# Switching block 1 to the seven-product first layer part-way through, with operand sums built in place from its conditioned input

A Trainium2 kernel in Tile, reviewed for correctness before it was run.

## The reference

~~~python
import numpy as np
import jax
import jax.numpy as jnp
def _softmax(x, axis=-1):
    return jax.nn.softmax(x, axis=axis)
def _gelu(x):
    return jax.nn.gelu(x, approximate=True)
def _silu(x):
    return jax.nn.silu(x)
def _sigmoid(x):
    return jax.nn.sigmoid(x)
def _layernorm(x, axis=-1, eps=1e-05):
    m = jnp.mean(x, axis=axis, keepdims=True)
    v = jnp.var(x, axis=axis, keepdims=True)
    return (x - m) / jnp.sqrt(v + eps)
def _scatter_add(tgt, idx, src, axis=0):
    return tgt.at[idx].add(src)
def _segment_sum(src, seg, n):
    return jax.ops.segment_sum(src, seg, n)
kernel_name = 'mk_adaln_ffn_d1_seqx_r4_644fcb'
def setup_inputs(seed: int=0):
    np.random.seed(seed)
    _w = jnp.asarray
    def _rec_inputs():
        import jax
        import jax.numpy as jnp
        _rk = jax.random.key(seed)
        x = -7.109e-05 + 0.9999 * jax.random.normal(jax.random.fold_in(_rk, 1), (128, 64, 512), jnp.float32)
        _lenS = 64 - jax.random.randint(jax.random.fold_in(_rk, 7), (128,), 0, max(1, 64 // 4) + 1, jnp.int32)
        _lenS2 = 64 - jax.random.randint(jax.random.fold_in(_rk, 8), (128,), 0, max(1, 64 // 4) + 1, jnp.int32)
        itok_B_1_198 = jax.random.randint(jax.random.fold_in(_rk, 11), (128,), 1, 199, jnp.int32)
        return (x, itok_B_1_198)
    x, itok_B_1_198 = _rec_inputs()
    def _L0_cond_setup():
        import jax, jax.numpy as jnp
        import numpy as np
        B, C, T = (128, 64, 512)
        S, D = (200, 64)
        key = jax.random.key(seed)
        k1, k2, k3 = jax.random.split(key, 3)
        x = jax.random.normal(k1, (B, C, T), dtype=jnp.float32)
        conditions = jax.random.randint(k2, (B,), 0, S, dtype=jnp.int64)
        weights = jax.random.normal(k3, (S, C, D), dtype=jnp.float32) / jnp.sqrt(jnp.float32(C))
        return {'x': x, 'conditions': conditions, 'weights': weights}
    _L0_cond_all = _L0_cond_setup()
    _L0_cond_in = {k: v for k, v in _L0_cond_all.items() if k in ('weights',)}
    del _L0_cond_all
    def _L0_ffn_setup():
        import jax, jax.numpy as jnp
        import numpy as np
        THRESHOLD = 0.05
        ACT_BITS = 4
        QMAX = 2 ** (ACT_BITS - 1) - 1
        EPS = 1e-08
        def ternarize(W, threshold):
            absW = jnp.abs(W)
            delta = threshold * jnp.max(absW)
            mask = absW > delta
            n = jnp.maximum(jnp.sum(mask), 1)
            alpha = jnp.sum(jnp.where(mask, absW, 0.0)) / n
            Wt = alpha * jnp.sign(W) * mask
            return W + jax.lax.stop_gradient(Wt - W)
        def ternary_linear(x, W, b, threshold=THRESHOLD):
            Wq = ternarize(W, threshold)
            return jnp.einsum('bsd,hd->bsh', x, Wq) + b
        def fp4_activation(x):
            scale = jnp.max(jnp.abs(x)) / QMAX + EPS
            q = jnp.clip(jnp.round(x / scale), -QMAX, QMAX) * scale
            return x + jax.lax.stop_gradient(q - x)
        key = jax.random.key(seed)
        k1, k2, k3, k4, k5 = jax.random.split(key, 5)
        B, S, D, H = (2, 1024, 512, 2048)
        x = jax.random.normal(k1, (B, S, D), dtype=jnp.float32)
        W1 = jax.random.normal(k2, (H, D), dtype=jnp.float32) * (1.0 / np.sqrt(D))
        b1 = jax.random.normal(k3, (H,), dtype=jnp.float32) * 0.02
        W2 = jax.random.normal(k4, (D, H), dtype=jnp.float32) * (1.0 / np.sqrt(H))
        b2 = jax.random.normal(k5, (D,), dtype=jnp.float32) * 0.02
        return {'x': x, 'W1': W1, 'b1': b1, 'W2': W2, 'b2': b2}
    _L0_ffn_all = _L0_ffn_setup()
    _L0_ffn_in = {k: v for k, v in _L0_ffn_all.items() if k in ('W1', 'b1', 'W2', 'b2')}
    del _L0_ffn_all
    return {'x': x, 'itok_B_1_198': itok_B_1_198, 'L0_cond_weights': _L0_cond_in['weights'], 'L0_ffn_W1': _L0_ffn_in['W1'], 'L0_ffn_b1': _L0_ffn_in['b1'], 'L0_ffn_W2': _L0_ffn_in['W2'], 'L0_ffn_b2': _L0_ffn_in['b2']}
def reference(x, itok_B_1_198, L0_cond_weights, L0_ffn_W1, L0_ffn_b1, L0_ffn_W2, L0_ffn_b2):
    import jax
    import jax.numpy as jnp
    def _L0_cond_ref(x, conditions, weights):
        import jax, jax.numpy as jnp
        import numpy as np
        B, C, T = (128, 64, 512)
        S, D = (200, 64)
        w = weights[conditions]
        return jnp.einsum('bct,bcd->bdt', x, w)
    def _L0_ffn_ref(x, W1, b1, W2, b2):
        import jax, jax.numpy as jnp
        import numpy as np
        THRESHOLD = 0.05
        ACT_BITS = 4
        QMAX = 2 ** (ACT_BITS - 1) - 1
        EPS = 1e-08
        def ternarize(W, threshold):
            absW = jnp.abs(W)
            delta = threshold * jnp.max(absW)
            mask = absW > delta
            n = jnp.maximum(jnp.sum(mask), 1)
            alpha = jnp.sum(jnp.where(mask, absW, 0.0)) / n
            Wt = alpha * jnp.sign(W) * mask
            return W + jax.lax.stop_gradient(Wt - W)
        def ternary_linear(x, W, b, threshold=THRESHOLD):
            Wq = ternarize(W, threshold)
            return jnp.einsum('bsd,hd->bsh', x, Wq) + b
        def fp4_activation(x):
            scale = jnp.max(jnp.abs(x)) / QMAX + EPS
            q = jnp.clip(jnp.round(x / scale), -QMAX, QMAX) * scale
            return x + jax.lax.stop_gradient(q - x)
        h = ternary_linear(x, W1, b1)
        h = jax.nn.gelu(h, approximate=False)
        y = ternary_linear(h, W2, b2)
        return fp4_activation(y)
    x = x + _L0_ffn_ref(_L0_cond_ref(x, itok_B_1_198, L0_cond_weights), L0_ffn_W1, L0_ffn_b1, L0_ffn_W2, L0_ffn_b2)
    return x
_drawn_inputs = setup_inputs
def setup_inputs(seed=0):
    import zlib
    import numpy as np
    out = dict(_drawn_inputs(seed))
    spreads = {}
    factors = {}
    for name, (base, spread) in spreads.items():
        noise = np.random.default_rng([zlib.crc32(name.encode()), seed]).standard_normal(out[name].shape)
        drawn = base * np.exp(spread * noise) if base else spread * noise
        out[name] = jnp.asarray(drawn.astype(out[name].dtype))
    for name, factor in factors.items():
        out[name] = (out[name] * factor).astype(out[name].dtype)
    return out
~~~

## The kernel before

This version passed the check below.

~~~python
from contextlib import ExitStack
import concourse.bass as bass
import concourse.tile as tile
from concourse import bass_isa, mybir
from concourse._compat import with_exitstack
from concourse.masks import make_identity
F32 = mybir.dt.float32
BF16 = mybir.dt.bfloat16
F32R = mybir.dt.float32r
F8 = mybir.dt.float8e4
F16 = mybir.dt.float16
I8 = mybir.dt.int8
I32 = mybir.dt.int32
AF = mybir.ActivationFunctionType
ALU = mybir.AluOpType
AX = mybir.AxisListType
PSUM = bass.MemoryType.PSUM
P = 128
THRESHOLD = 0.05
QMAX = 7.0
EPS = 1e-8
UP = 64.0
class InOrder:
    def __init__(self, tc, engine):
        self._tc, self._engine = tc, engine
    def __getattr__(self, name):
        make = getattr(self._engine, name)
        return lambda *args, **kw: self._tc.keep_in_program_order(make(*args, **kw))
@with_exitstack
def tile_cond_ternary_ffn(
    ctx: ExitStack,
    tc: tile.TileContext,
    x: bass.AP,
    conditions: bass.AP,
    weights: bass.AP,
    W1: bass.AP,
    b1: bass.AP,
    W2: bass.AP,
    b2: bass.AP,
    out: bass.AP,
):
    nc = tc.nc
    pe, act, dve, pool, sp = (
        InOrder(tc, e) for e in (nc.tensor, nc.scalar, nc.vector, nc.gpsimd, nc.sync)
    )
    B, C, T = x.shape
    S, _, D = weights.shape
    NT = T // P
    NH = W1.shape[1]
    assert 2 * C == P and 2 * D == P and C == D and W1.shape == (P, NH, NT, P)
    PAIRS = 4
    BLK = PAIRS * P
    NB = B // (2 * PAIRS)
    NG = 4
    GH = NH // NG
    WCH = GH * T
    LAG = 2
    SEVEN = range(2, NB)
    HELD = NH // 2
    LAST = 5
    KNOWN = NB - 4
    AWAY = 2
    HALF = BLK // 2
    ADDED = [3, 4, 5, 6, 7, 12, 13, 14]
    const = ctx.enter_context(tc.tile_pool(name="const", bufs=1))
    big = ctx.enter_context(tc.tile_pool(name="big", bufs=20))
    gather = ctx.enter_context(tc.tile_pool(name="gather", bufs=1))
    half = ctx.enter_context(tc.tile_pool(name="half", bufs=8))
    quarter = ctx.enter_context(tc.tile_pool(name="quarter", bufs=4))
    ps_c = ctx.enter_context(tc.tile_pool(name="ps_c", bufs=2, space=PSUM))
    ps_h = ctx.enter_context(tc.tile_pool(name="ps_h", bufs=2, space=PSUM))
    ps_y = ctx.enter_context(tc.tile_pool(name="ps_y", bufs=1, space=PSUM))
    dram = ctx.enter_context(tc.tile_pool(name="dram", bufs=1, space=bass.MemoryType.DRAM))
    y_dram = [
        dram.tile([P, PAIRS, T], F32, tag=f"y{n}", name=f"y_dram_{n}") for n in range(NB - 1)
    ]
    x_blk = x.rearrange("(n j p) c t -> n (p c) j t", j=PAIRS, p=2)
    out_blk = out.rearrange("(n j p) c t -> n (p c) j t", j=PAIRS, p=2)
    def pair_of_pairs(h):
        return slice(h * PAIRS // 2, (h + 1) * PAIRS // 2)
    def load_x(n):
        xt = big.tile([P, PAIRS, T], F32, tag="big", name=f"xt_{n}")
        for h in range(2):
            js = pair_of_pairs(h)
            sp.dma_start(out=xt[:, js, :], in_=x_blk[n][:, js, :])
        return [xt[:, pair_of_pairs(h), :] for h in range(2)]
    first = big.tile([P, 4, P], F32, tag="big", name="first")
    cond_i, cond_f, wrap = (first[:, i, : B // 2] for i in range(3))
    cond_i = cond_i.bitcast(I32)
    sp.dma_start(out=cond_i, in_=conditions)
    nat1, nat2 = [], []
    PIECES = [[slice(0, GH)], [slice(0, GH)], [slice(0, 2), slice(2, GH)]]
    PIECES.append([slice(0, 2), slice(2, 3), slice(3, GH)])
    W1f = W1.rearrange("p k c h -> p k (c h)")
    for g in range(NG):
        w = big.tile([P, GH, T], F32, tag="big", name=f"nat1_{g}")
        for ks in PIECES[g]:
            sp.dma_start(out=w[:, ks, :], in_=W1f[:, g * GH :, :][:, ks, :])
        nat1.append(w)
    x_next = load_x(0)
    b1t = const.tile([P, NH], F32)
    sp.dma_start(out=b1t, in_=b1)
    for g in range(NG):
        w = big.tile([P, GH, T], F32, tag="big", name=f"nat2_{g}")
        sp.dma_start(out=w, in_=W2[:, g * GH : (g + 1) * GH, :])
        nat2.append(w)
    b2b = const.tile([P, T], F32)
    sp.dma_start(out=b2b, in_=b2.partition_broadcast(P))
    ones_b = const.tile([P, P], BF16)
    pool.memset(ones_b, 1.0)
    ident_f = const.tile([P, P], F32)
    make_identity(nc, ident_f)
    ones_f = const.tile([P, P], F32)
    pool.memset(ones_f, 1.0)
    unused = const.tile([P, 1], F32)
    act.activation(unused, ones_f[:, :1], AF.Gelu)
    chan = const.tile([P, 1], I32)
    for h in range(2):
        pool.iota(chan[h * C : (h + 1) * C, :], pattern=[[0, 1]], base=0, channel_multiplier=1)
    chan_f = const.tile([P, 1], F32)
    dve.tensor_copy(chan_f, chan)
    rows = const.tile([P, B // 2], I32)
    dve.tensor_copy(cond_f, cond_i)
    dve.tensor_scalar(wrap, cond_f, 0.0, float(S), ALU.is_lt, ALU.mult)
    dve.tensor_tensor(cond_f, cond_f, wrap, ALU.add)
    dve.tensor_scalar(cond_f, cond_f, 0.0, float(S - 1), ALU.max, ALU.min)
    dve.tensor_scalar(rows, cond_f, float(C), chan_f, ALU.mult, ALU.add)
    def half_of(h):
        return slice(h * C, (h + 1) * C)
    table = weights.rearrange("s c d -> (s c) d")
    diag = const.tile([P, PAIRS, P], F32)
    pool.memset(diag, 0.0)
    def fetch(n, j):
        pair = n * PAIRS + j
        if j == 0:
            gathered[n] = gather.tile([P, PAIRS, D], F32, tag="wg", name=f"wg_{n}")
        pool.indirect_dma_start(
            out=gathered[n][:, j, :],
            out_offset=None,
            in_=table,
            in_offset=bass.IndirectOffsetOnAxis(ap=rows[:, pair : pair + 1], axis=0),
        )
    def place(n, j):
        for h in range(2):
            out = diag[half_of(h), j, h * D : (h + 1) * D]
            pool.tensor_scalar(out, gathered[n][half_of(h), j, :], UP, None, ALU.mult)
    def place_all(n):
        for h in range(2):
            out = diag[half_of(h), :, h * D : (h + 1) * D]
            pool.tensor_scalar(out, gathered[n][half_of(h)], UP, None, ALU.mult)
    gathered = {}
    def parts(n):
        return [
            big.tile([P, NT, BLK], t, tag="big", name=f"x{k}_{n}")
            for k, t in enumerate((F32R, F16))
        ]
    def split(src, hi, lo, engine=dve):
        act.copy(hi, src)
        engine.tensor_tensor(lo, src, hi, ALU.subtract)
    def pair_of(xt, j):
        return xt[j // 2][:, j % 2, :]
    def mix(xp, j, pc):
        for c in range(NT):
            pe.matmul(
                out=pc[:, c, :],
                lhsT=xp[:, c * P : (c + 1) * P],
                rhs=diag[:, j, :],
                start=True,
                stop=True,
            )
    def condition(n, j, xp, two):
        pc = ps_c.tile([P, NT, P], F32, tag="pc", name=f"pc_{n}_{j}")
        mix(xp, j, pc)
        split(pc, *(t[:, :, j * P : (j + 1) * P] for t in two))
    def spread(top1, out, wide_top, space=ps_c, tag="pc"):
        dve.tensor_copy(wide_top, top1.to_broadcast([P, P]))
        tops = space.tile([P, P], F32, tag=tag, name=f"tops_{out.name}")
        pe.transpose(tops, wide_top, ident_f)
        return tops
    def thresholds(w, top, room):
        top1 = const.tile([P, 1], F32, name=f"top1_{w}")
        dve.tensor_reduce(top1, top, AX.X, ALU.max)
        delta = const.tile([P, 1], F32, name=f"delta_{w}")
        tops = spread(top1, delta, room)
        yield
        dve.tensor_reduce(delta, tops, AX.X, ALU.max)
        dve.tensor_scalar(delta, delta, THRESHOLD, None, ALU.mult)
        minus = const.tile([P, 1], F32, name=f"minus_{w}")
        dve.tensor_scalar(minus, delta, -1.0, None, ALU.mult)
        yield delta, minus
    def alpha_of(w, sums, count):
        dve.tensor_scalar(count, count, 1.0, None, ALU.max)
        dve.reciprocal(count, count)
        alpha = const.tile([P, 1], F32, name=f"alpha_{w}")
        dve.tensor_tensor(alpha, sums, count, ALU.mult)
        return alpha
    def flat(w):
        return w.rearrange("p a b -> p (a b)")
    signs = [big.tile([P, 2, WCH], BF16, tag="big", name=f"signs_{i}") for i in range(2)]
    masks = [big.tile([P, 2, WCH], BF16, tag="big", name=f"masks_{i}") for i in range(2)]
    terns = [big.tile([P, 2, WCH], BF16, tag="big", name=f"terns_{i}") for i in range(2)]
    junk = big.tile([P, 2, WCH], BF16, tag="big", name="junk")
    above = junk[:, 0, :]
    top_1 = const.tile([P, sum(map(len, PIECES))], F32)
    sums1 = const.tile([P, NG], F32)
    def group1(tiles, g):
        return tiles[g // 2][:, g % 2, :]
    def sign1(g):
        act.activation(group1(signs, g), flat(nat1[g]), AF.Sign)
    mags = nat1[: NG - 1]
    def abs1(g):
        if g == NG - 1:
            mags.append(big.tile([P, GH, T], F32, tag="big", name="mag"))
        act.activation(flat(mags[g]), flat(nat1[g]), AF.Abs)
    idle = ps_h.tile([P, T], F32, tag="ph", name="idle")
    pool.memset(above[:, :T], 1.0)
    for _ in range(46):
        pe.matmul(out=idle, lhsT=ones_b, rhs=above[:, :T], start=True, stop=True)
    for j in range(PAIRS):
        fetch(0, j)
    at = 0
    for g in range(NG):
        for ks in PIECES[g]:
            dve.tensor_reduce(
                top_1[:, at : at + 1],
                flat(nat1[g][:, ks, :]),
                AX.X,
                ALU.max,
                apply_absolute_value=True,
            )
            at += 1
        if g < NG - 1:
            sign1(g)
            abs1(g)
    place_all(0)
    two_next = parts(0)
    pcs = []
    def mix0(j):
        home, tag = [(ps_c, "pc"), (ps_h, "ph"), (ps_y, "py0"), (ps_y, "py1")][j]
        pc = home.tile([P, NT, P], F32, tag=tag, name=f"pc_0_{j}")
        mix(pair_of(x_next, j), j, pc)
        pcs.append(pc)
    def hi0(j):
        act.copy(two_next[0][:, :, j * P : (j + 1) * P], pcs[j])
    def lo0(j):
        part = slice(j * P, (j + 1) * P)
        dve.tensor_tensor(
            two_next[1][:, :, part], pcs[j], two_next[0][:, :, part], ALU.subtract
        )
    find = thresholds("w1", top_1, first[:, 3, :P])
    next(find)
    delta1, minus1 = next(find)
    for j in range(PAIRS):
        mix0(j)
    hi0(0)
    hi0(1)
    def mask1(g, part=slice(0, WCH)):
        dve.tensor_scalar(
            group1(masks, g)[:, part], flat(mags[g])[:, part], delta1, None, ALU.is_gt
        )
    def signed1(g, part=slice(0, WCH)):
        dve.tensor_tensor(
            group1(terns, g)[:, part],
            group1(masks, g)[:, part],
            group1(signs, g)[:, part],
            ALU.mult,
        )
    def count1(g):
        for i in range(WCH // P):
            pe.matmul(
                out=number,
                lhsT=group1(masks, g)[:, i * P : (i + 1) * P],
                rhs=ones_b[:, :1],
                start=(g == 0 and i == 0),
                stop=(g == NG - 1 and i == WCH // P - 1),
                skip_group_check=True,
            )
    def above1(g):
        act.activation(
            above, flat(mags[g]), AF.Relu, bias=minus1, accum_out=sums1[:, g : g + 1]
        )
    parts1 = slice(0, WCH // 2), slice(WCH // 2, WCH)
    wf1 = [half.tile([P, 2, NT, P], F32R, tag="half", name=f"wf1_{i}") for i in range(2)]
    w1f = [wf1[i // 2][:, i % 2] for i in range(4)]
    cond = {0: two_next}
    hidden = {}
    wide1 = {}
    wide2 = {}
    ypsum = {}
    ys = []
    ymax = const.tile([P, NB, PAIRS], F32)
    alpha = {}
    def widen1(n, hc):
        if n == 0:
            w = w1f[hc % 4]
            g, i = divmod(hc, GH)
            pool.tensor_copy(flat(w), group1(terns, g)[:, i * T : (i + 1) * T])
        else:
            w = w1f[hc % 2]
            pool.tensor_copy(flat(w), w1t[:, hc])
        wide1[n, hc] = w
    def widen2(n, hc):
        if n == 0 and hc < NH - LAG:
            w = w2f[hc % 4]
        else:
            w = w2f[hc % 2]
        if n == 0:
            g, i = divmod(hc, GH)
            pool.tensor_copy(w, group1(terns2, g)[:, i * T : (i + 1) * T])
        else:
            pool.tensor_copy(w, w2t[:, hc])
        wide2[n, hc] = w
    halves = slice(0, HALF), slice(HALF, BLK)
    def layer1(n, hc, ph):
        for k in range(2):
            w = wide1[n, hc] if k == 0 else w1t[:, hc].rearrange("p (c h) -> p c h", c=NT)
            for c in range(NT):
                pe.matmul(
                    out=ph,
                    lhsT=w[:, c, :],
                    rhs=cond[n][k][:, c, :],
                    start=(c == 0 and k == 0),
                    stop=(c == NT - 1 and k == 1),
                )
    def layer1_0(n, hc, ph, part=slice(0, BLK), between={}):
        g, i = divmod(hc, GH)
        narrow = group1(terns, g)[:, i * T : (i + 1) * T].rearrange("p (c h) -> p c h", c=NT)
        for k in range(2):
            w = narrow if k else wide1[n, hc]
            for c in range(NT):
                between.get((k, c), lambda: None)()
                pe.matmul(
                    out=ph,
                    lhsT=w[:, c, :],
                    rhs=cond[n][k][:, c, part],
                    start=(c == 0 and k == 0),
                    stop=(c == NT - 1 and k == 1),
                )
    def bend(n, hc, ph, two, hf, engine=None):
        act.activation(hf, ph, AF.Gelu, bias=b1t[:, hc : hc + 1], scale=alpha[1])
        up(two[0], hf)
        if engine is None:
            open_low[n, hc] = lambda: rest(two, hf)
        else:
            open_low[n, hc] = lambda: rest_in_two(two, hf, engine)
        hidden[n, hc] = two
    open_low = {}
    def two_of(n, hc):
        if not low_parts:
            t = half.tile([P, 4, BLK], F16, tag="half", name="low_parts")
            low_parts.extend(t[:, i, :] for i in range(4))
        if n == NB - 1 and hc == HELD:
            t = big.tile([P, NH - HELD, BLK], F16, tag="big", name="low_last")
            low_parts[:] = [t[:, i, :] for i in range(NH - HELD)]
        high = quarter.tile([P, BLK], F32R, tag="quarter", name=f"h_{n}_{hc}")
        return high, low_parts[hc % len(low_parts)]
    low_parts = []
    def up(high, h):
        act.activation(high, h, AF.Copy, scale=UP)
    def rest_in_two(two, h, engine):
        engine.tensor_scalar(h, h, UP, None, ALU.mult)
        engine.tensor_tensor(two[1], h, two[0], ALU.subtract)
    def rest(two, h):
        dve.scalar_tensor_tensor(two[1], h, UP, two[0], ALU.mult, ALU.subtract)
    def low(n, hc):
        open_low.pop((n, hc), lambda: None)()
    def layer2(n, hc, js=range(PAIRS), ks=(1, 0), ends=None):
        two = hidden[n, hc]
        w = wide2[n, hc], group2_of(hc) if n == 0 and hc < NH - LAG else w2t[:, hc]
        begins, ends = ks[0], ks[-1] if ends is None else ends
        if n not in ypsum:
            ypsum[n] = [
                ps_y.tile([P, T], F32, tag=f"py{j}", name=f"py{j}_{n}") for j in range(PAIRS)
            ]
        for k in ks:
            for j in js:
                pe.matmul(
                    out=ypsum[n][j],
                    lhsT=two[k][:, j * P : (j + 1) * P],
                    rhs=w[k],
                    start=(hc == 0 and k == begins and ends != begins),
                    stop=(hc == NH - 1 and k == ends),
                    skip_group_check=True,
                )
    def both_layer2(n, hc):
        if n == 0:
            layer2(n, hc, ks=(0, 1) if hc % 2 == 0 else (1, 0))
        elif hc in (0, NH - 1):
            layer2(n, hc, (0, 1), (1, 0))
            layer2(n, hc, (2, 3), (0, 1))
        else:
            layer2(n, hc)
    def result(n, j):
        if j == 0:
            ys.append(big.tile([P, PAIRS, T], F32, tag="big", name=f"y{n}"))
        dve.scalar_tensor_tensor(
            ys[n][:, j, :], ypsum[n][j], alpha[3], b2b, ALU.mult, ALU.add
        )
    def largest(n, j):
        dve.tensor_reduce(
            ymax[:, n, j : j + 1], ys[n][:, j, :], AX.X, ALU.max, apply_absolute_value=True
        )
    waiting = {}
    high0, low0 = [], []
    rings = [half.tile([P, 2, BLK], F32, tag="half", name=f"ring_{i}") for i in range(5)]
    ring = [t[:, i, :] for t in rings for i in range(2)]
    ring += [quarter.tile([P, BLK], F32, tag="quarter", name=f"ring_{i}") for i in (10, 11)]
    def early(hc, between={}):
        slot = (hc + 4) % 6
        if slot < 2:
            ph = ps_h.tile([P, BLK], F32, tag="ph", name=f"ph_0_{hc}")
        else:
            ph = ps_y.tile([P, BLK], F32, tag=f"py{slot - 2}", name=f"ph_0_{hc}")
        for part in halves if hc == 0 else [slice(0, BLK)]:
            layer1_0(0, hc, ph[:, part], part, between)
        waiting[hc] = ph
    def early_bend(hc):
        if hc % 4 == 0:
            high0.append(big.tile([P, 4, BLK], F32R, tag="big", name=f"high0_{hc}"))
        if hc % 8 == 0:
            low0.append(big.tile([P, 8, BLK], F16, tag="big", name=f"low0_{hc}"))
        two = high0[-1][:, hc % 4, :], low0[-1][:, hc % 8, :]
        on_pool = hc in (0, 2, 9, NH - 1)
        bend(0, hc, waiting.pop(hc), two, ring[hc % len(ring)], pool if on_pool else None)
        if hc in (0, 2):
            low(0, hc)
    def alpha_1():
        count = const.tile([P, 1], F32, name="count1")
        dve.tensor_copy(count, number)
        yield
        all_of = ps_c.tile([P, 1], F32, tag="pc", name="all1")
        pe.matmul(out=all_of, lhsT=ones_f, rhs=count, start=True, stop=True)
        dve.tensor_scalar(count, all_of, 1.0, None, ALU.max)
        dve.reciprocal(count, count)
        yield
        total = ps_c.tile([P, NG], F32, tag="pc", name="total1")
        pe.matmul(out=total, lhsT=ones_f, rhs=sums1, start=True, stop=True)
        kept = const.tile([P, 1], F32, name="kept1")
        dve.tensor_reduce(kept, total, AX.X, ALU.add)
        alpha[0] = const.tile([P, 1], F32, name="alpha_w1")
        dve.tensor_scalar(alpha[0], kept, count, delta1, ALU.mult, ALU.add)
        alpha[1] = without_up(0)
    def without_up(i):
        a = const.tile([P, 1], F32, name=f"alpha_up_{i}")
        dve.tensor_scalar(a, alpha[i], 1.0 / UP, None, ALU.mult)
        return a
    top_2 = const.tile([P, NG], F32)
    delta = []
    sums2 = const.tile([P, 2, NG], F32)
    terns2 = []
    def group2(g):
        return group1(terns2, g)
    def group2_of(hc):
        g, i = divmod(hc, GH)
        return group2(g)[:, i * T : (i + 1) * T]
    def largest2(g):
        dve.tensor_reduce(
            top_2[:, g : g + 1], flat(nat2[g]), AX.X, ALU.max, apply_absolute_value=True
        )
    def signed2(g):
        delta2, minus2 = delta
        below = junk[:, g % 2, :]
        if g % 2 == 0:
            terns2.append(big.tile([P, 2, WCH], BF16, tag="big", name=f"terns2_{g}"))
        dve.tensor_scalar(below, flat(nat2[g]), minus2, None, ALU.is_lt)
        dve.scalar_tensor_tensor(
            group2(g), flat(nat2[g]), delta2, below, ALU.is_gt, ALU.subtract
        )
    def count2(g):
        act.activation(
            group1(masks, 2 + g % 2), group2(g), AF.Square, accum_out=sums2[:, 1, g : g + 1]
        )
    def sum2(g):
        dve.tensor_tensor_reduce(
            out=flat(nat2[g]),
            in0=flat(nat2[g]),
            in1=group2(g),
            scale=1.0,
            scalar=0.0,
            op0=ALU.mult,
            op1=ALU.add,
            accum_out=sums2[:, 0, g : g + 1],
        )
    def alpha_2():
        total = ps_c.tile([P, 2, NG], F32, tag="pc", name="total2")
        pe.matmul(
            out=total.rearrange("p a g -> p (a g)"),
            lhsT=ones_f,
            rhs=sums2.rearrange("p a g -> p (a g)"),
            start=True,
            stop=True,
        )
        both = const.tile([P, 2], F32, name="both2")
        dve.tensor_reduce(both, total, AX.X, ALU.add)
        alpha[2] = alpha_of("w2", both[:, 0:1], both[:, 1:2])
        alpha[3] = without_up(2)
    mask1(0, parts1[0])
    signed1(0, parts1[0])
    for j in range(2):
        fetch(1, j)
    widen1(0, 0)
    widen1(0, 1)
    for j in range(2, PAIRS):
        fetch(1, j)
    lo0(0)
    lo0(1)
    hi0(2)
    hi0(3)
    lo0(2)
    lo0(3)
    early(0)
    early(1)
    mask1(0, parts1[1])
    signed1(0, parts1[1])
    widen1(0, 2)
    widen1(0, 3)
    abs1(3)
    for g in range(NG):
        above1(g)
    number = ps_c.tile([P, 1], F32, tag="pc", name="number")
    count1(0)
    early(2)
    mask1(1)
    signed1(1)
    widen1(0, 4)
    early(3)
    mask1(2)
    mask1(3)
    signed1(2)
    widen1(0, 5)
    place_all(1)
    widen1(0, 6)
    for g in range(1, NG):
        count1(g)
    find = alpha_1()
    next(find)
    early(4, {(1, 0): lambda: next(find), (1, 2): lambda: next(find, None)})
    widen1(0, 7)
    early(5)
    widen1(0, 8)
    early_bend(0)
    early_bend(1)
    wf2 = half.tile([P, 2, T], F32R, tag="half", name="wf2")
    w2f = [wf2[:, i, :] for i in range(2)]
    w2f += [quarter.tile([P, T], F32R, tag="quarter", name=f"wf2_{i}") for i in (2, 3)]
    find = thresholds("w2", top_2, above.bitcast(F32)[:, :P])
    def behind(hc):
        if hc == 6:
            largest2(0)
        if 6 <= hc < 6 + NG - 1:
            largest2(hc - 5)
        if hc == 7:
            sign1(3)
        if hc == 8:
            signed1(3)
        if hc == 11:
            delta.extend(next(find))
            signed2(0)
        if hc == 12:
            for i in (1, 3):
                low(0, i)
            signed2(1)
        if hc in (13, 14):
            widen2(0, hc - 13)
    for hc in range(6, NH):
        early(hc, {(1, 0): lambda: next(find)} if hc == 11 else {})
        if hc + 3 < NH:
            widen1(0, hc + 3)
        early_bend(hc - 4)
        behind(hc)
    for hc in range(NH - 4, NH):
        early_bend(hc)
    for hc in (4, 5, 6, 7):
        low(0, hc)
    w1t = big.tile([P, NH, T], F8, tag="big", name="w1t")
    x_next = load_x(1)
    def kept(t, g, tiles):
        act.copy(flat(t[:, g * GH : (g + 1) * GH]), group1(tiles, g), saturate=False)
    for hc in range(NH - LAG):
        if hc + 2 < NH - LAG:
            widen2(0, hc + 2)
        both_layer2(0, hc)
        if hc == 0:
            signed2(2)
        if hc == 1:
            for i in (8, 10, 11):
                low(0, i)
        if hc == 5:
            low(0, 9)
        if hc == NH - LAG - 3:
            low(0, NH - 1)
        if hc < NG:
            kept(w1t, hc, terns)
        if hc == 4:
            two_next = parts(1)
            w2t = big.tile([P, NH, T], F8, tag="big", name="w2t")
        if hc in (5, 7, 9, 11):
            j = (hc - 5) // 2
            condition(1, j, pair_of(x_next, j), two_next)
            count2(j)
            kept(w2t, j, terns2)
            if j == 0:
                signed2(3)
            if j == 1:
                for i in range(12, NH - 1):
                    low(0, i)
            for g in {9: [0, 1], 11: [2, 3]}.get(hc, []):
                sum2(g)
    cond[1] = two_next
    x_next, two_next = [], []
    hf = ring[:2]
    widen1(1, 0)
    widen2(0, NH - LAG)
    w1p = w1t.rearrange("p (k two) m -> p k two m", two=2)
    a11, a12 = w1p[:, :, 0, : 2 * P], w1p[:, :, 0, 2 * P :]
    a21, a22 = w1p[:, :, 1, : 2 * P], w1p[:, :, 1, 2 * P :]
    extra = {}
    def sums_of(k):
        if not sums:
            for i in range(2):
                sums.append(half.tile([P, NH // 4, 4, 2 * P], F8, tag="half", name=f"sums_{i}"))
        return [sums[k // 4][:, k % 4, i] for i in range(4)]
    sums = []
    def add_weights(k, part):
        s0, s1, s2, s3 = sums_of(k)
        if part == 0:
            pool.tensor_tensor(s0, a21[:, k], a22[:, k], ALU.add, saturate=False)
            pool.tensor_tensor(s3, a11[:, k], a21[:, k], ALU.subtract, saturate=False)
        else:
            dve.tensor_tensor(s1, s0, a11[:, k], ALU.subtract, saturate=False)
            dve.tensor_tensor(s2, a12[:, k], s1, ALU.subtract, saturate=False)
    def widen7(k, g):
        s0, _, _, s3 = sums_of(k)
        if g == 0:
            pool.tensor_copy(flat(w1f[0]), w1t[:, 2 * k])
        elif g == 1:
            pool.tensor_copy(flat(w1f[1][:, :2]), s0)
            pool.tensor_copy(flat(w1f[1][:, 2:]), a22[:, k])
        elif g == 2:
            pool.tensor_copy(flat(w1f[2]), flat(sums[k // 4][:, k % 4, 1:3]))
        else:
            pool.tensor_copy(flat(w1f[3][:, :2]), s3)
    def parts7(n):
        return (
            big.tile([P, 6, HALF], F32R, tag="big", name=f"xb_{n}"),
            big.tile([P, 8, HALF], F32R, tag="big", name=f"xt_{n}"),
            big.tile([P, 14, HALF], F16, tag="big", name=f"xl_{n}"),
        )
    def condition7(n, j, xp, two):
        xb, xt, xl = two
        cols = slice(j * C, (j + 1) * C)
        pc = ps_c.tile([P, NT, P], F32, tag="pc", name=f"pc_{n}_{j}")
        mix(xp, j, pc)
        t = xp.rearrange("p (a c d) -> p a c d", a=4, c=2)
        b12 = t[:, 3]
        act.copy(b12, pc[:, :2, C:])
        act.copy(xb[:, :4, cols], pc[:, :, :C])
        act.copy(xb[:, 4:, cols], pc[:, 2:, C:])
        dve.tensor_tensor(t[:, 0], b12, pc[:, :2, :C], ALU.subtract)
        dve.tensor_tensor(t[:, 2], pc[:, 2:, C:], b12, ALU.subtract)
        dve.tensor_tensor(t[:, 1], pc[:, 2:, C:], t[:, 0], ALU.subtract)
        dve.tensor_tensor(t[:, 3], pc[:, 2:, :C], t[:, 1], ALU.subtract)
        dve.tensor_tensor(xl[:, :4, cols], pc[:, :, :C], xb[:, :4, cols], ALU.subtract)
        dve.tensor_tensor(xl[:, 4:6, cols], pc[:, 2:, C:], xb[:, 4:, cols], ALU.subtract)
        t8 = t.rearrange("p a c d -> p (a c) d")
        hi, lo = xt[:, :, cols], xl[:, 6:, cols]
        return lambda: act.copy(hi, t8), lambda: dve.tensor_tensor(lo, t8, hi, ALU.subtract)
    def quarter_x(n, j):
        sp.dma_start(out=extra["x"][:, j % 2, :], in_=x_blk[n][:, j, :])
    def product(out, w, b, k, first=False, last=False):
        for c in range(2):
            pe.matmul(
                out=out,
                lhsT=w[k][:, c, :],
                rhs=b[k][:, c, :],
                start=(first and c == 0),
                stop=(last and c == 1),
                skip_group_check=True,
            )
    def seven(n, k, behind, before, last):
        xb, xt, xl = cond[n]
        b11, b21, b22 = [(xb[:, i : i + 2], xl[:, i : i + 2]) for i in (0, 2, 4)]
        t1, t2, t3, t4 = [(xt[:, i : i + 2], xl[:, i + 6 : i + 8]) for i in (0, 2, 4, 6)]
        x, y = extra["xy"] if k % 2 == 0 else extra["xy"][::-1]
        x, y = x[:, :HALF], y[:, :HALF]
        z = extra["z"]
        p4, p5 = z[:, :HALF], z[:, HALF:]
        def both(w, narrow):
            return w, narrow.rearrange("p (c h) -> p c h", c=2)
        s0, s1, s2, s3 = sums_of(k)
        w11, w12 = both(w1f[0][:, :2], a11[:, k]), both(w1f[0][:, 2:], a12[:, k])
        w22 = both(w1f[1][:, 2:], a22[:, k])
        u0, u1 = both(w1f[1][:, :2], s0), both(w1f[2][:, :2], s1)
        u2, u3 = both(w1f[2][:, 2:], s2), both(w1f[3][:, :2], s3)
        def tokens(t):
            return t.rearrange("p (j h d) -> p h j d", j=PAIRS, h=2)
        def turned(t):
            return t.rearrange("p (j d) -> p j d", j=PAIRS)
        def gelu7(i, h):
            act.activation(h, h, AF.Gelu, bias=b1t[:, 2 * k + i : 2 * k + i + 1], scale=alpha[1])
        def high7(i, h):
            hc = 2 * k + i
            hidden[n, hc] = two = two_of(n, hc)
            up(two[0], h)
            open_low[n, hc] = lambda: rest(two, h)
        ha, hb = hf[0], hf[1]
        if n == NB - 1 and k % 2 == 1:
            ha, hb = extra["x"][:, 0, :], extra["x"][:, 1, :]
        ha_2, hb_2 = tokens(ha), tokens(hb)
        behind(0)
        product(x, w11, b11, 0, first=True)
        product(p5, u0, t1, 0, first=True)
        product(p4, w22, t4, 0)
        product(x, w11, b11, 1, last=True)
        act.copy(ha_2[:, 0], turned(x))
        product(p5, u0, t1, 1, last=True)
        product(p4, w22, t4, 1, last=True)
        act.copy(hb_2, z.rearrange("p (h j d) -> p h j d", h=2, j=PAIRS))
        behind(1)
        product(y, w12, b21, 1, first=True)
        product(y, w12, b21, 0, last=True)
        dve.tensor_tensor(ha_2[:, 0], turned(y), ha_2[:, 0], ALU.add)
        product(x, u1, t2, 0)
        product(x, u1, t2, 1, last=True)
        act.copy(ha_2[:, 1], turned(x))
        behind(2)
        product(p5, u2, b22, 1)
        product(p5, u2, b22, 0, last=True)
        dve.tensor_tensor(ha_2[:, 1], turned(p5), ha_2[:, 1], ALU.add)
        behind(3)
        layer2(*before[0], (0, 1), (0,), ends=1)
        product(x, u3, t3, 0)
        product(x, u3, t3, 1, last=True)
        dve.tensor_tensor(
            hb_2, turned(x).unsqueeze(1).to_broadcast([P, 2, PAIRS, C]), hb_2, ALU.add
        )
        gelu7(0, ha)
        behind(4)
        if last:
            high7(0, ha)
            gelu7(1, hb)
        else:
            gelu7(1, hb)
            high7(0, ha)
        if before[0][0] < NB - 1 or before[0][1] < HELD:
            layer2(*before[0], (0, 1), (1,), ends=1)
            layer2(*before[0], (2, 3), (1,), ends=0)
            layer2(*before[1], ks=(1,), ends=0)
        layer2(*before[0], (2, 3), (0,), ends=0)
        layer2(*before[1], ks=(0,), ends=0)
        high7(1, hb)
        for i in range(2):
            low(n, 2 * k + i)
        behind(6)
    steps = [(n, hc) for n in range(NB) for hc in range(NH)]
    top_known = const.tile([P, 1], F32, name="top_known")
    scale = const.tile([P, 1], F32, name="scale")
    inverse = const.tile([P, 1], F32, name="inverse")
    order = [*range(AWAY, NB - 2), *range(AWAY), NB - 2]
    units = [(n, h) for n in order for h in range(2)]
    xs, back, quantized, unstored = {}, {}, [], []
    def steps_of(scale, inverse, top):
        dve.tensor_scalar(scale, top, 1.0 / QMAX, EPS, ALU.mult, ALU.add)
        dve.reciprocal(inverse, scale)
    def keep(n):
        sp.dma_start(out=y_dram[n], in_=ys[n])
    def fetch_x(n):
        xs[n] = load_x(n)
        if n < AWAY:
            t = big.tile([P, PAIRS, T], F32, tag="big", name=f"y_back_{n}")
            sp.dma_start(out=t, in_=y_dram[n])
            back[n] = t
    def y_of(n, h):
        return back.get(n, ys[n])[:, pair_of_pairs(h), :]
    def steps_in(y):
        return y.bitcast(I8)[:, : y.shape[1]]
    def quantize(i):
        y = flat(y_of(*units[i]))
        act.activation(steps_in(y), y, AF.Identity, scale=inverse)
    def add_x(i):
        n, h = units[i]
        x = flat(xs[n][h])
        dve.scalar_tensor_tensor(
            x, steps_in(flat(y_of(n, h))), scale, x, ALU.mult, ALU.add
        )
    def store(i):
        n, h = units[i]
        sp.dma_start(out=out_blk[n][:, pair_of_pairs(h), :], in_=xs[n][h])
    done = [0, 0, AWAY]
    def next_steps():
        if done[0] < len(units):
            quantize(done[0])
            done[0] += 1
    def next_out(kept):
        if done[1] < done[0] - kept:
            add_x(done[1])
            store(done[1])
            done[1] += 1
            if done[1] % 2 == 0:
                ahead_x(2 if done[1] == 2 else 1)
    def ahead_x(count):
        for _ in range(count):
            i = done[2]
            if i < len(order):
                fetch_x(order[i])
            elif i == len(order):
                xs[NB - 1] = load_x(NB - 1)
            done[2] += 1
    def eight(s):
        n, hc = steps[s]
        if hc < NH - 1:
            widen1(n, hc + 1)
        else:
            widen7(0, 0)
        widen2(*steps[s + 1 - LAG])
        if hc == 0:
            extra["x"] = half.tile([P, 2, T], F32, tag="half", name="x_quarters")
            for j in range(2):
                quarter_x(n + 1, j)
            two_next.append(parts7(n + 1))
        if 2 <= hc < 2 + PAIRS:
            fetch(n + 1, hc - 2)
        if 7 <= hc < 7 + PAIRS:
            place(n + 1, hc - 7)
        for part in range(2):
            if hc - part in ADDED:
                add_weights(ADDED.index(hc - part), part)
        if hc == NH - 2:
            widen7(0, 2)
            widen7(0, 3)
        two = two_of(n, hc)
        ph = ps_h.tile([P, BLK], F32, tag="ph", name=f"ph_{n}_{hc}")
        layer1(n, hc, ph)
        bend(n, hc, ph, two, hf[hc % 2])
        hidden[n, hc] = two
        if hc == NH - 1:
            widen7(0, 1)
        if 8 <= hc < 8 + PAIRS:
            j = hc - 8
            for part in condition7(n + 1, j, extra["x"][:, j % 2, :], two_next[-1]):
                part()
            if j + 2 < PAIRS:
                quarter_x(n + 1, j + 2)
            cond[n + 1] = two_next[-1]
        if hc == LAG:
            for j in range(PAIRS):
                largest(n - 1, j)
            keep(n - 1)
        if s == NH + 1:
            alpha_2()
        both_layer2(*steps[s - LAG])
        if steps[s - LAG][1] == NH - 1:
            for j in range(PAIRS):
                result(n - 1, j)
        low(n, hc)
    tops_known = []
    def widened(top, name):
        top1 = const.tile([P, 1], F32, name=f"top1_{name}")
        dve.tensor_reduce(top1, top.rearrange("p n j -> p (n j)"), AX.X, ALU.max)
        dve.tensor_copy(ones_f, top1.to_broadcast([P, P]))
        return ones_f
    def largest_of(wide, out, space, tag):
        tops = space.tile([P, P], F32, tag=tag, name=f"tops_{out.name}")
        pe.transpose(tops, wide, ident_f)
        dve.tensor_reduce(out, tops, AX.X, ALU.max)
    def pair(n, k):
        s = n * NH + 2 * k
        ahead = (k + 1) % (NH // 2)
        final = n == NB - 1
        leaves = final and ahead == 0
        before = steps[s - 2], steps[s - 1]
        def results(js):
            for j in js:
                result(n - 1, j)
        def behind(i):
            if i == 0 and n >= KNOWN:
                if n == KNOWN and k < 2:
                    fetch_x(order[k])
                if k != 1 and (n > KNOWN or k > PAIRS - 1) and not (final and k > LAST):
                    next_steps()
                    next_out(True)
            second = n >= KNOWN and k in ((0, 3) if final else (0, NH // 2 - 1) if n > KNOWN else (NH // 2 - 1,))
            if i == 3 and n == KNOWN and k == PAIRS - 1:
                largest_of(tops_known.pop(), top_known, ps_c, "pc")
                steps_of(scale, inverse, top_known)
            if i == 0:
                if k == 1:
                    results(range(1, PAIRS))
                widen2(*before[1])
                if k == 0 and not final:
                    two_next.append(parts7(n + 1))
            if i == 1 and not leaves:
                widen7(ahead, 1)
            if i == 2:
                if parting:
                    parting[0][0]()
                if second:
                    next_steps()
                if not leaves:
                    widen7(ahead, 0)
            if i == 4:
                if not leaves:
                    widen7(ahead, 3)
                if 2 <= k < 2 + PAIRS and not final:
                    place(n + 1, k - 2)
                if k < PAIRS and not final:
                    fetch(n + 1, k)
                if not leaves:
                    widen7(ahead, 2)
                if parting:
                    parting.pop()[1]()
                if k in (1, 2):
                    for j in (2 * k - 2, 2 * k - 1):
                        largest(n - 1, j)
                if second:
                    next_out(True)
                if final and k == LAST:
                    next_out(False)
                if final:
                    return
                if k == 1:
                    quarter_x(n + 1, 0)
                    quarter_x(n + 1, 1)
                if k in (4, 5):
                    quarter_x(n + 1, k - 2)
                if 3 <= k < 3 + PAIRS:
                    xp = extra["x"][:, (k - 3) % 2, :]
                    parting.append(condition7(n + 1, k - 3, xp, two_next[-1]))
                    cond[n + 1] = two_next[-1]
            if i == 6:
                widen2(*steps[s])
                if k == 0:
                    results([0])
                if k == 2:
                    keep(n - 1)
                    if n == KNOWN:
                        tops_known.append(widened(ymax[:, :KNOWN], "known"))
        seven(n, k, behind, before, leaves)
    s = NH
    parting = []
    while s < len(steps):
        n, hc = steps[s]
        if n in SEVEN:
            if s == SEVEN[0] * NH:
                extra["xy"] = [ps_h.tile([P, BLK], F32, tag="ph", name=f"xy_{i}") for i in range(2)]
                extra["z"] = ps_c.tile([P, BLK], F32, tag="pc", name="z")
            pair(n, hc // 2)
            s += 2
        else:
            eight(s)
            s += 1
    n = NB - 1
    res = xs[n]
    quant = flat(diag).bitcast(I8).rearrange("p (k t) -> p k t", k=PAIRS)
    last = big.tile([P, PAIRS, T], F32, tag="big", name="y_last")
    def last_x(j):
        x = res[j // 2][:, j % 2, :]
        dve.scalar_tensor_tensor(x, quant[:, j, :], scale, x, ALU.mult, ALU.add)
        sp.dma_start(out=out_blk[n][:, j, :], in_=x)
    assert done[1] == len(units)
    widen2(*steps[-1])
    pool.drain()
    lows = [(hc, 1) for hc in range(HELD, NH - 1)]
    rest_of = [(NH - 2, 0), (NH - 1, 0), (NH - 1, 1)]
    whole = lows + [(NH - 1, 1), (NH - 1, 0), (NH - 2, 0)]
    tail = [(0, *t) for t in lows + rest_of] + [(1, *t) for t in whole]
    tail += [(2, *t) for t in whole[::-1]] + [(3, *t) for t in whole]
    for i, (j, hc, k) in enumerate(tail):
        final = all(j != t[0] for t in tail[i + 1 :])
        layer2(n, hc, [j], (k,), k if final else 1 - k)
        if not final:
            continue
        y = last[:, j, :]
        dve.scalar_tensor_tensor(y, ypsum[n][j], alpha[3], b2b, ALU.mult, ALU.add)
        act.activation(quant[:, j, :], y, AF.Identity, scale=inverse)
        dve.tensor_reduce(
            ymax[:, n, j : j + 1], y, AX.X, ALU.max, apply_absolute_value=True
        )
        if j == PAIRS - 1:
            wide = widened(ymax[:, KNOWN:], "rest")
        last_x(j)
    top_rest = const.tile([P, 1], F32, name="top_rest")
    largest_of(wide, top_rest, ps_h, "ph")
    larger = const.tile([P, 1], I32, name="larger")
    dve.tensor_tensor(larger, top_rest, top_known, ALU.is_gt)
    again = nc.values_load(
        larger[0:1, 0:1],
        min_val=0,
        max_val=1,
        skip_runtime_bounds_check_because="a comparison writes 0 or 1",
    )
    with tc.If(again):
        dve.tensor_tensor(top_rest, top_rest, top_known, ALU.max)
        steps_of(scale, inverse, top_rest)
        for n in range(NB):
            xt = load_x(n)
            yt = last
            if n < NB - 1:
                yt = big.tile([P, PAIRS, T], F32, tag="big", name=f"again_{n}")
                sp.dma_start(out=yt, in_=y_dram[n])
            for j in range(PAIRS):
                y = yt[:, j, :]
                act.activation(quant[:, j, :], y, AF.Identity, scale=inverse)
                dve.scalar_tensor_tensor(
                    xt[j // 2][:, j % 2, :],
                    quant[:, j, :],
                    scale,
                    xt[j // 2][:, j % 2, :],
                    ALU.mult,
                    ALU.add,
                )
            for h in range(2):
                sp.dma_start(out=out_blk[n][:, pair_of_pairs(h), :], in_=xt[h])
_INS = [
    "x",
    "itok_B_1_198",
    "L0_cond_weights",
    "L0_ffn_W1",
    "L0_ffn_b1",
    "L0_ffn_W2",
    "L0_ffn_b2",
]
LAID_OUT = {
    "itok_B_1_198": lambda a: a.reshape(-1, 2).T.repeat(P // 2, axis=0),
    "L0_ffn_W1": lambda a: a.reshape(-1, P, a.shape[1] // P, P).transpose(3, 0, 2, 1),
    "L0_ffn_b1": lambda a: a.reshape(-1, P).T,
    "L0_ffn_W2": lambda a: a.reshape(a.shape[0], -1, P).transpose(2, 1, 0),
}
def kernel(**inputs):
    import numpy as np
    import concourse.bacc as bacc
    from concourse.bass_utils import run_bass_kernel_spmd
    nc = bacc.Bacc("TRN2", target_bir_lowering=False, num_devices=1)
    arrays, args = {}, []
    for name in _INS:
        a = np.ascontiguousarray(LAID_OUT.get(name, np.asarray)(np.asarray(inputs[name])))
        arrays[f"in_{name}"] = a
        args.append(
            nc.dram_tensor(
                f"in_{name}", a.shape, mybir.dt.from_np(a.dtype), kind="ExternalInput"
            ).ap()
        )
    shape = inputs["x"].shape
    args.append(nc.dram_tensor("out_0", shape, F32, kind="ExternalOutput").ap())
    with tile.TileContext(nc) as tc:
        tile_cond_ternary_ffn(tc, *args)
    r = run_bass_kernel_spmd(nc, [arrays], core_ids=[0])
    return r.results[0]["out_0"]
~~~

## The change

The first layer of block 1 now runs with eight products per pair of hidden chunks only for its first six chunks. From pair `SWITCH = 3` on it uses the seven-product scheme that blocks 2 and later already use. The operand sums for block 1 are formed in place in the tile that held its input, then split into a float32r part and a float16 part. The weight sums, conditioning of block 2, `keep` and part of the fp8 copying of W2 are moved to steps where their engines have room.

~~~diff
--- before.py
+++ after.py
@@ -54,15 +54,14 @@
     NG = 4
     GH = NH // NG
     WCH = GH * T
     LAG = 2
-    SEVEN = range(2, NB)
     HELD = NH // 2
     LAST = 5
     KNOWN = NB - 4
     AWAY = 2
     HALF = BLK // 2
-    ADDED = [3, 4, 5, 6, 7, 12, 13, 14]
+    SWITCH = 3
     const = ctx.enter_context(tc.tile_pool(name="const", bufs=1))
     big = ctx.enter_context(tc.tile_pool(name="big", bufs=20))
     gather = ctx.enter_context(tc.tile_pool(name="gather", bufs=1))
     half = ctx.enter_context(tc.tile_pool(name="half", bufs=8))
@@ -77,10 +76,11 @@
     x_blk = x.rearrange("(n j p) c t -> n (p c) j t", j=PAIRS, p=2)
     out_blk = out.rearrange("(n j p) c t -> n (p c) j t", j=PAIRS, p=2)
     def pair_of_pairs(h):
         return slice(h * PAIRS // 2, (h + 1) * PAIRS // 2)
+    whole_x = {}
     def load_x(n):
-        xt = big.tile([P, PAIRS, T], F32, tag="big", name=f"xt_{n}")
+        xt = whole_x[n] = big.tile([P, PAIRS, T], F32, tag="big", name=f"xt_{n}")
         for h in range(2):
             js = pair_of_pairs(h)
             sp.dma_start(out=xt[:, js, :], in_=x_blk[n][:, js, :])
         return [xt[:, pair_of_pairs(h), :] for h in range(2)]
@@ -153,8 +153,14 @@
         return [
             big.tile([P, NT, BLK], t, tag="big", name=f"x{k}_{n}")
             for k, t in enumerate((F32R, F16))
         ]
+    def parts_of_1():
+        hi = big.tile([P, NT, BLK], F32R, tag="big", name="x0_1")
+        lows = big.tile([P, 2 * NT, BLK], F16, tag="big", name="x1_1")
+        high_sums = big.tile([P, PAIRS, T], F32R, tag="big", name="xt_high")
+        low_sums = lows[:, NT:, :].rearrange("p c t -> p (c t)")
+        return hi, lows[:, :NT, :], high_sums, low_sums.rearrange("p (j t) -> p j t", j=PAIRS)
     def split(src, hi, lo, engine=dve):
         act.copy(hi, src)
         engine.tensor_tensor(lo, src, hi, ALU.subtract)
     def pair_of(xt, j):
@@ -167,12 +173,14 @@
                 rhs=diag[:, j, :],
                 start=True,
                 stop=True,
             )
-    def condition(n, j, xp, two):
+    def condition(n, j, xp, two, whole=False):
         pc = ps_c.tile([P, NT, P], F32, tag="pc", name=f"pc_{n}_{j}")
         mix(xp, j, pc)
         split(pc, *(t[:, :, j * P : (j + 1) * P] for t in two))
+        if whole:
+            act.copy(xp.rearrange("p (c t) -> p c t", c=NT), pc)
     def spread(top1, out, wide_top, space=ps_c, tag="pc"):
         dve.tensor_copy(wide_top, top1.to_broadcast([P, P]))
         tops = space.tile([P, P], F32, tag=tag, name=f"tops_{out.name}")
         pe.transpose(tops, wide_top, ident_f)
@@ -591,15 +599,16 @@
             low(0, NH - 1)
         if hc < NG:
             kept(w1t, hc, terns)
         if hc == 4:
-            two_next = parts(1)
+            two_next = parts_of_1()
             w2t = big.tile([P, NH, T], F8, tag="big", name="w2t")
         if hc in (5, 7, 9, 11):
             j = (hc - 5) // 2
-            condition(1, j, pair_of(x_next, j), two_next)
+            condition(1, j, pair_of(x_next, j), two_next[:2], True)
             count2(j)
-            kept(w2t, j, terns2)
+            if j < 2:
+                kept(w2t, j, terns2)
             if j == 0:
                 signed2(3)
             if j == 1:
                 for i in range(12, NH - 1):
@@ -666,22 +675,51 @@
         hi, lo = xt[:, :, cols], xl[:, 6:, cols]
         return lambda: act.copy(hi, t8), lambda: dve.tensor_tensor(lo, t8, hi, ALU.subtract)
     def quarter_x(n, j):
         sp.dma_start(out=extra["x"][:, j % 2, :], in_=x_blk[n][:, j, :])
+    def sums_of_x():
+        b11, b12, b21, b22 = (whole_sums(whole_x[1], r, h) for r in range(2) for h in range(2))
+        dve.tensor_tensor(b11, b12, b11, ALU.subtract)
+        dve.tensor_tensor(b12, b22, b12, ALU.subtract)
+        dve.tensor_tensor(b22, b22, b11, ALU.subtract)
+        dve.tensor_tensor(b21, b21, b22, ALU.subtract)
+        act.copy(cond[1][2], whole_x[1])
+    def low_sums_of_x(j):
+        js = pair_of_pairs(j)
+        dve.tensor_tensor(
+            cond[1][3][:, js], whole_x[1][:, js], cond[1][2][:, js], ALU.subtract
+        )
+    def whole_sums(t, r, h):
+        t = t.rearrange("p j (r c h d) -> p r c h j d", r=2, c=2, h=2)
+        return t[:, r, :, h]
+    def whole_parts(t, r, h):
+        t = t.rearrange("p (r c) (j h d) -> p r c h j d", r=2, h=2, d=C)
+        return t[:, r, :, h]
+    def operands(n):
+        if n == 1:
+            hi, lo, high_sums, low_sums = cond[n]
+            b = [(whole_parts(hi, *i), whole_parts(lo, *i)) for i in ((0, 0), (1, 0), (1, 1))]
+            t = [
+                (whole_sums(high_sums, *i), whole_sums(low_sums, *i))
+                for i in ((0, 0), (1, 1), (0, 1), (1, 0))
+            ]
+        else:
+            xb, xt, xl = cond[n]
+            b = [(xb[:, i : i + 2], xl[:, i : i + 2]) for i in (0, 2, 4)]
+            t = [(xt[:, i : i + 2], xl[:, i + 6 : i + 8]) for i in (0, 2, 4, 6)]
+        return b + t
     def product(out, w, b, k, first=False, last=False):
         for c in range(2):
             pe.matmul(
                 out=out,
                 lhsT=w[k][:, c, :],
-                rhs=b[k][:, c, :],
+                rhs=b[k][:, c],
                 start=(first and c == 0),
                 stop=(last and c == 1),
                 skip_group_check=True,
             )
     def seven(n, k, behind, before, last):
-        xb, xt, xl = cond[n]
-        b11, b21, b22 = [(xb[:, i : i + 2], xl[:, i : i + 2]) for i in (0, 2, 4)]
-        t1, t2, t3, t4 = [(xt[:, i : i + 2], xl[:, i + 6 : i + 8]) for i in (0, 2, 4, 6)]
+        b11, b21, b22, t1, t2, t3, t4 = operands(n)
         x, y = extra["xy"] if k % 2 == 0 else extra["xy"][::-1]
         x, y = x[:, :HALF], y[:, :HALF]
         z = extra["z"]
         p4, p5 = z[:, :HALF], z[:, HALF:]
@@ -807,43 +845,41 @@
                 xs[NB - 1] = load_x(NB - 1)
             done[2] += 1
     def eight(s):
         n, hc = steps[s]
-        if hc < NH - 1:
+        leaves = hc == 2 * SWITCH - 1
+        if not leaves:
             widen1(n, hc + 1)
         else:
-            widen7(0, 0)
+            widen7(SWITCH, 0)
         widen2(*steps[s + 1 - LAG])
         if hc == 0:
             extra["x"] = half.tile([P, 2, T], F32, tag="half", name="x_quarters")
             for j in range(2):
                 quarter_x(n + 1, j)
             two_next.append(parts7(n + 1))
+        if leaves:
+            place(n + 1, 0)
         if 2 <= hc < 2 + PAIRS:
             fetch(n + 1, hc - 2)
-        if 7 <= hc < 7 + PAIRS:
-            place(n + 1, hc - 7)
         for part in range(2):
-            if hc - part in ADDED:
-                add_weights(ADDED.index(hc - part), part)
-        if hc == NH - 2:
-            widen7(0, 2)
-            widen7(0, 3)
+            if 2 <= hc - part < 5:
+                add_weights(hc - part + 1, part)
+        if hc == 2 * SWITCH - 2:
+            widen7(SWITCH, 2)
+            widen7(SWITCH, 3)
+        if hc in (3, 4):
+            low_sums_of_x(hc - 3)
         two = two_of(n, hc)
         ph = ps_h.tile([P, BLK], F32, tag="ph", name=f"ph_{n}_{hc}")
         layer1(n, hc, ph)
         bend(n, hc, ph, two, hf[hc % 2])
         hidden[n, hc] = two
-        if hc == NH - 1:
-            widen7(0, 1)
-        if 8 <= hc < 8 + PAIRS:
-            j = hc - 8
-            for part in condition7(n + 1, j, extra["x"][:, j % 2, :], two_next[-1]):
-                part()
-            if j + 2 < PAIRS:
-                quarter_x(n + 1, j + 2)
-            cond[n + 1] = two_next[-1]
-        if hc == LAG:
+        if hc < 2:
+            kept(w2t, hc + 2, terns2)
+        if leaves:
+            widen7(SWITCH, 1)
+        if hc == 2 * SWITCH - 1:
             for j in range(PAIRS):
                 largest(n - 1, j)
             keep(n - 1)
         if s == NH + 1:
@@ -852,8 +888,10 @@
         if steps[s - LAG][1] == NH - 1:
             for j in range(PAIRS):
                 result(n - 1, j)
         low(n, hc)
+        if hc == 1:
+            sums_of_x()
     tops_known = []
     def widened(top, name):
         top1 = const.tile([P, 1], F32, name=f"top1_{name}")
         dve.tensor_reduce(top1, top.rearrange("p n j -> p (n j)"), AX.X, ALU.max)
@@ -872,8 +910,12 @@
         def results(js):
             for j in js:
                 result(n - 1, j)
         def behind(i):
+            if i == 0 and SWITCH < k + (n - 1) * NH // 2 <= NH // 2:
+                add_weights((k + 2) % (NH // 2), 1)
+            if i == 6 and n == 1:
+                add_weights((k + 3) % (NH // 2), 0)
             if i == 0 and n >= KNOWN:
                 if n == KNOWN and k < 2:
                     fetch_x(order[k])
                 if k != 1 and (n > KNOWN or k > PAIRS - 1) and not (final and k > LAST):
@@ -939,10 +981,10 @@
     s = NH
     parting = []
     while s < len(steps):
         n, hc = steps[s]
-        if n in SEVEN:
-            if s == SEVEN[0] * NH:
+        if s >= NH + 2 * SWITCH:
+            if s == NH + 2 * SWITCH:
                 extra["xy"] = [ps_h.tile([P, BLK], F32, tag="ph", name=f"xy_{i}") for i in range(2)]
                 extra["z"] = ps_c.tile([P, BLK], F32, tag="pc", name="z")
             pair(n, hc // 2)
             s += 2
~~~

## The check

The check is the build for the chip, then a run in the instruction-level simulator with its race detector on. The run must end, and the outputs must be finite and agree with the reference within bounds. The ways it can end:

A. it passes
B. a data race: two accesses to the same memory (SBUF, PSUM or DRAM) that nothing orders, a PSUM bank conflict among them
C. a semaphore race: a wait that different increments can meet, or an increment or clear that is not ordered with a wait and can change what the wait sees
D. deadlock or hang: instructions wait on each other for ever, whether the build finds the cycle, the simulator stops, or the run times out
E. NaN or inf turns up in an output or on the way
F. wrong values: finite, but they differ from the reference by more than the check allows
G. a read of memory that was never written or still holds another tile's data, or an access out of bounds
H. the build refuses the kernel: no space, an operand or instruction that the hardware rules do not allow, or a check of the builder such as low-precision accumulation
I. the chip stops the program with an error

## The review, before the run

**Seven-product algebra for block 1: safe.** `whole_sums(t, r, h)` splits T as (r c h d) = 2·2·2·64, which matches `pc[:, c, h*64+d]`. The in-place chain leaves T1 at (0,0), T3 at (0,1), T2 at (1,1) and b21−T2 at (1,0). `operands` picks (0,0), (1,1), (0,1), (1,0), the same order as `condition7`. The column order (j d) agrees with `turned(x)`.

**Shapes.** `rhs=b[k][:, c]` becomes [P, 4, 64] against an output of [P, 256]. The element counts agree, so only a strict builder shape check would object. The DVE sums have three free dims, as the existing `hb_2` add does.

**Overwriting x: safe.** `act.copy(xp..., pc)` follows the `mix` that reads the same pair. `load_x(1)` fetches x again for the output. `sums_of_x` at hc 1 and `low_sums_of_x` at hc 3 and 4 all precede pair 3.

**Weight sums: safe.**
- k = 3, 4, 5 are complete by hc 5.
- Part 0 of 6, 7, 0, 1, 2 comes at the ends of pairs 3 to 7. Part 1 comes at the start of the following pair, the last at (2,0).
- Each `widen7(ahead, …)` comes later: 6 in pair 5, 0 in pair 7, 2 in pair (2,1).

**Block 2 conditioning: safe.** `place(2,0)` is at hc 5 and `place(2,1..3)` in pairs 3 to 5. Each comes before its `condition7`. `fetch(2,3)` is issued twice, at hc 5 and at k = 3, with the same data and before `place(2,3)`.

**Slots: safe.** `big` gains `xt_high` and a longer `xt_1`. During block 1 about 13 of its 20 slots are live. `half` still peaks at 8 and `quarter` at 4. `xy` and `z` take over PSUM slots that the `ph` and `pc` tiles have finished with.

**W2's fp8 copy: the place that deserves the least trust.**
- Earlier, `kept(w2t, j, terns2)` wrote all four groups at hc 5, 7, 9, 11 of block 0. Now only groups 0 and 1 are written there.
- `eight` runs `if hc < 2: kept(w2t, hc + 2, terns2)`. Group 2 (chunks 8–11) is therefore written at s = 16, and group 3 (chunks 12–15) at s = 17.
- The second layer lags by two, so `both_layer2(*steps[s - LAG])` at s = 16 is `layer2(0, 14)`.
- Its narrow operand is `group2_of(hc) if n == 0 and hc < NH - LAG else w2t[:, hc]`. With NH − LAG = 14 the test 14 < 14 is false, so it takes `w2t[:, 14]`.
- Chunk 14 lies in group 3, which is written one step later. `widen2(0, 14)` fills only the wide operand, from `terns2`, so it does not help.

Tile builds dependencies from program order. The four k = 1 matmuls of `layer2(0, 14)` have no writer of those bytes to wait for. The later `kept(w2t, 3)` is merely ordered after them as write-after-read. `w2t` got its slot at `kept(w2t, 0)`, so bytes 14·512 to 15·512 of each partition still hold whatever tile had that slot before. All accesses are ordered, so this is not a race. The simulator should refuse the read.

`layer2(0, 15)` at s = 17 comes after group 3 is written and is safe. `widen2(1, 0)` reads group 0 and is safe.

If the read were let through, stale fp8 bytes would multiply the low parts of the hidden chunk, giving NaN or a small error.

Chances: A 3%, B 1%, C 1%, D 3%, E 4%, F 4%, G 78%, H 5%, I 1%.

Forecast: G

## The result

The version read memory that it had not written, or went out of bounds.

~~~text
RuntimeError: Attempt to read data for sbuf tensor w2t_702 (id: 78) accessed memory that's potentially conflicting with
  - high0_0_465 (line 427, id: 59)
~~~

## The repair

A later version passed the same check. Against the failing version:

~~~diff
--- before.py
+++ after.py
@@ -374,7 +374,7 @@
         open_low.pop((n, hc), lambda: None)()
     def layer2(n, hc, js=range(PAIRS), ks=(1, 0), ends=None):
         two = hidden[n, hc]
-        w = wide2[n, hc], group2_of(hc) if n == 0 and hc < NH - LAG else w2t[:, hc]
+        w = wide2[n, hc], group2_of(hc) if n == 0 else w2t[:, hc]
         begins, ends = ks[0], ks[-1] if ends is None else ends
         if n not in ypsum:
             ypsum[n] = [
~~~

## Why

**The fault.** The change delays half of the fp8 copy of W2, and the last quarter of it passes one of its readers. In block 0, `kept(w2t, j, terns2)` used to run at hc 5, 7, 9 and 11 and filled all four groups of `w2t`. It now stands under `if j < 2:`, so block 0 writes only groups 0 and 1, at hc 5 and 7. The other two are written by the new lines in `eight`:

`if hc < 2:`
`kept(w2t, hc + 2, terns2)`

With `NH` = 16, `eight` starts at s = 16, where (n, hc) = (1, 0). Group 2, chunks 8 to 11, is written at s = 16. Group 3, chunks 12 to 15, is written at s = 17.

**The reader.** `both_layer2(*steps[s - LAG])` at s = 16 is chunk (0, 14). In `layer2` the narrow operand is

`group2_of(hc) if n == 0 and hc < NH - LAG else w2t[:, hc]`

`NH - LAG` is 14, so chunk 14 is the first chunk of block 0 to take `w2t`. It lies in group 3, which no instruction has written yet. `widen2(0, 14)` does not help: it takes `terns2` and fills only the wide operand.

**How the message comes about.** `w2t` holds 16 · 512 = 8192 bytes per partition. A `high0` tile holds 4 · 512 · 4 = 8192 bytes and has the same tag, `big`. `high0_0` holds chunks 0 to 3 and is last read by `layer2(0, 3)`. `w2t` is first written at hc 5 and took that slot. Chunk 14 is bytes 7168 to 7679, which still belong to chunk 3's part of `high0_0`. The matmuls have no earlier writer of those bytes to depend on, and `kept(w2t, 3, terns2)` comes later in program order. Hence the read of `w2t` that conflicts with `high0_0`.

The message names the two tiles, not the instruction. The code leaves one candidate:
- Earlier chunks of block 0 take `group2_of(hc)`.
- `layer2(0, 15)` at s = 17 follows group 3's copy in the same trip.
- `widen2(1, 0)`, also at s = 17, reads group 0, and every later read follows both late copies.

**The repair.** One line of `layer2` changes to `group2_of(hc) if n == 0 else w2t[:, hc]`. Chunks 14 and 15 now take their narrow operand from `terns2`, whose group 3 is written by `signed2(3)` at hc 5 of block 0. The values are the signs that `kept` would have copied, and the dtype pairing is the one already used for chunks 0 to 13.

This is a cure: the premature read is gone, and the remaining reads of `w2t` follow their copies. Chunk 15 was already safe, so moving it keeps one rule for the whole block. The life of `terns2` ends no later than s = 17, where `kept(w2t, 3, terns2)` reads it anyway.

Nothing else differs between the failing and the repaired version. The switch at pair 3, the in-place sums, the weight sums and the second `fetch(2, 3)` therefore stand in a version that passes.

**Not settled.** Moving `kept(w2t, 3, terns2)` ahead of `layer2(0, 14)` should also put the write before the read, at the cost of more copying in that trip (not run). How far the output would have been off is not shown either.

## On a chip

Yes, by the code: nothing there makes the matmul wait for the copy, so the chip would take chunk 3's leftover float32r bytes as fp8 weights for the low part of chunk 14 and put wrong terms into block 0's second layer. How large they would be, and whether any byte would decode to NaN, is not shown.

## The review in hindsight

The review was right, in letter and in cause. The step that decided it was to put numbers on the lag: at s = 16 the second layer works on (0, 14), "the test 14 < 14 is false", and chunk 14 "lies in group 3, which is written one step later". It also closed the ways out, `widen2(0, 14)` and chunk 15, so that one instruction group was left.

Two statements rest on less. "If the read were let through" it foresaw "NaN or a small error", but the weights should be only −1, 0 or 1, and nothing shown bounds what a stale byte decodes to. "During block 1 about 13 of its 20 slots are live" came without a count; the later version passing shows only that the slots suffice.

## What to carry to other kernels

When a change delays the writing of a tile piece by piece, list every reader of that tile and compare the trip of each read with the trip that writes that very piece. With a software lag, put numbers on both sides: here a reader two steps behind still needed the last group one step before it was written. Look hardest at a condition such as `hc < NH - LAG` that picks between two sources, because it can encode the old moment at which the second source was complete. Automatic ordering does not help, since a read placed before its write in program order is not made to wait for that write.
